# A change to a kernel

A Trainium2 kernel in Tile for eight cores. Each change is traced through the code before it is run; then its result is given, and at the end why.

## The inputs

From the reference program:

~~~python
kernel_name = 'mk_seq_postln_d1_jaxref_r8_3449e5'
~~~

The reference program's inputs, by name, type and shape, before any split over the cores:

~~~text
L0_attn_x: bfloat16 [2, 1024, 256]
L0_attn_Wq: bfloat16 [256, 256]
L0_attn_Wk: bfloat16 [256, 64]
L0_attn_Wv: bfloat16 [256, 64]
L0_attn_Wo: bfloat16 [256, 256]
L0_ffn_router_w: bfloat16 [8, 256]
L0_ffn_gate_up_proj: bfloat16 [8, 256, 1024]
L0_ffn_down_proj: bfloat16 [8, 512, 256]
L0_ffn_shared_gate_w: bfloat16 [256, 512]
L0_ffn_shared_up_w: bfloat16 [256, 512]
L0_ffn_shared_down_w: bfloat16 [512, 256]
~~~

## The kernel

This version passes the check below.

~~~python
from contextlib import ExitStack
import ml_dtypes
import numpy as np
import concourse.bass as bass
import concourse.tile as tile
from concourse import mybir
from concourse.replica_groups import get_cc_xor_peer_info
BF = mybir.dt.bfloat16
F32 = mybir.dt.float32
U32 = mybir.dt.uint32
I32 = mybir.dt.int32
OP = mybir.AluOpType
AF = mybir.ActivationFunctionType
AX = mybir.AxisListType
ET = mybir.EngineType
SLOPES = [2.0 ** (-0.5 * (i + 1)) for i in range(4)]
PAIRS = [
    [(0, 0, 128), (1, 0, 128)],
    [(2, 0, 128), (3, 0, 128)],
    [(1, 1, 128), (0, 1, 96)],
    [(2, 1, 128), (3, 1, 128)],
    [(3, 2, 128), (2, 2, 64)],
]
CAP = 64
QK2 = 6300.0
def input_shard_spec():
    return {"L0_attn_x": ("core_a", None, None)}
def _bf(a):
    return a.astype(ml_dtypes.bfloat16).astype(np.float64)
def _consts():
    c = np.zeros((8, 128, 32), np.float32)
    p = np.arange(128, dtype=np.float64)
    c[:, :, 0] = (np.arange(8) % 4 != 0).astype(np.float32)[:, None]
    c[:, :, 1] = 256.0 * (np.arange(8) % 4)[:, None] + p
    c[:, :, 2] = 1e-5
    c[:, :, 5:7] = -0.5
    c[:, :, 8:16] = 8.0 - np.arange(8)
    for g in range(4):
        c[:, 32 * g + 16 : 32 * g + 18, 3:5] = 1.0
        c[:, 32 * g + 18, 4] = -512.0 * SLOPES[g]
        c[:, 32 * g : 32 * g + 16, 16 + g] = 1.0
    return c
def _ktab():
    k = np.zeros((128, 512), np.float64)
    col = np.arange(512, dtype=np.float64)
    for g in range(4):
        v = 4.0 * SLOPES[g] * (col - 320)
        k[32 * g + 16] = _bf(v)
        k[32 * g + 17] = v - _bf(v)
        k[32 * g + 18] = 1.0
    return k.astype(ml_dtypes.bfloat16)
class _Slots:
    def __init__(self, pool, places):
        self.pool, self.places, self.n = pool, places, 0
    def tile(self, shape, dtype, name, tag):
        at = self.places[self.n % len(self.places)]
        self.n += 1
        return self.pool.tile(shape, dtype, name=f"{name}{tag}{self.n}", offset=at)
def kernel(tc, ins, outs):
    nc = tc.nc
    x = ins["L0_attn_x"]
    out = outs[0]
    V, S, G, T = nc.vector, nc.scalar, nc.gpsimd, nc.tensor
    cdram = nc.inline_tensor(_consts(), name="kconst")
    kdram = nc.inline_tensor(_ktab(), name="kbias")
    with ExitStack() as stack:
        P = stack.enter_context(tc.sbuf_pool(name="sb", bufs=1))
        W = stack.enter_context(tc.sbuf_pool(name="wk", bufs=3))
        PP = stack.enter_context(tc.psum_pool(name="ps", bufs=1))
        PS, PO, PM = _Slots(PP, (0, 4096)), _Slots(PP, (8192, 10240)), _Slots(PP, (12288, 14336))
        stack.enter_context(tc.manual_schedule(engines={ET.PE, ET.Activation, ET.DVE, ET.Pool, ET.SP}))
        wq = P.tile([128, 2, 256], BF, name="wq")
        wk = P.tile([128, 2, 64], BF, name="wk")
        wv = P.tile([128, 2, 64], BF, name="wv")
        wo = P.tile([128, 2, 256], BF, name="wo")
        rw = P.tile([8, 256], BF, name="rw")
        sgw = P.tile([128, 2, 512], BF, name="sgw")
        suw = P.tile([128, 2, 512], BF, name="suw")
        sdw = P.tile([128, 4, 256], BF, name="sdw")
        gu = P.tile([128, 8, 2, 1024], BF, name="gu")
        dn = P.tile([128, 8, 4, 256], BF, name="dn")
        xo = P.tile([128, 2, 256], BF, name="xo")
        xh = P.tile([128, 2, 256], BF, name="xh")
        cst = P.tile([128, 32], F32, name="cst")
        ktab = P.tile([128, 512], BF, name="ktab")
        kn = lambda ap: ap.rearrange("(n p) d -> p n d", p=128)
        nc.scalar.dma_start(out=wk[:], in_=kn(ins["L0_attn_Wk"]))
        nc.scalar.dma_start(out=wq[:], in_=kn(ins["L0_attn_Wq"]))
        nc.scalar.dma_start(out=ktab[:], in_=kdram[:, :])
        S.preload_act_table_set("exp_and_others")
        pid_sp = nc.sync.partition_id()
        r_sp = nc.sync.snap(pid_sp % 4)
        nc.sync.dma_start(out=xo[:], in_=kn(x[0, bass.ds(r_sp * 256, 256), :]))
        nc.sync.dma_start(out=cst[:], in_=cdram[bass.ds(pid_sp, 1)].rearrange("o p f -> (o p) f"))
        nc.sync.dma_start(out=xh[:], in_=kn(x[0, bass.ds(((r_sp + 3) % 4) * 256, 256), :]))
        nc.sync.dma_start(out=wv[:], in_=kn(ins["L0_attn_Wv"]))
        nc.sync.dma_start(out=wo[:], in_=kn(ins["L0_attn_Wo"]))
        nc.sync.dma_start(out=rw[:], in_=ins["L0_ffn_router_w"][:, :])
        nc.sync.dma_start(out=sgw[:], in_=kn(ins["L0_ffn_shared_gate_w"]))
        nc.sync.dma_start(out=suw[:], in_=kn(ins["L0_ffn_shared_up_w"]))
        nc.sync.dma_start(out=sdw[:], in_=kn(ins["L0_ffn_shared_down_w"]))
        for e in range(8):
            nc.sync.dma_start(out=gu[:, e], in_=kn(ins["L0_ffn_gate_up_proj"][e]))
            nc.sync.dma_start(out=dn[:, e], in_=kn(ins["L0_ffn_down_proj"][e]))
        ident = P.tile([128, 128], BF, name="ident")
        tri = P.tile([128, 128], BF, name="tri")
        upx = P.tile([128, 128], BF, name="upx")
        onesb = P.tile([128, 128], BF, name="onesb")
        G.memset(onesb[:], 1.0)
        G.affine_select(out=ident[:], in_=onesb[:], pattern=[[-1, 128]], compare_op=OP.is_equal, fill=0.0, base=0, channel_multiplier=1)
        G.affine_select(out=upx[:], in_=onesb[:], pattern=[[1, 128]], compare_op=OP.is_gt, fill=0.0, base=0, channel_multiplier=-1)
        G.affine_select(out=tri[:], in_=onesb[:], pattern=[[1, 128]], compare_op=OP.is_ge, fill=0.0, base=0, channel_multiplier=-1)
        io512 = P.tile([128, 512], BF, name="io512")
        G.iota(io512[:], pattern=[[1, 512]], base=-256, channel_multiplier=0, allow_small_or_imprecise_dtypes=True)
        eoff = P.tile([128, 8], BF, name="eoff")
        G.iota(eoff[:], pattern=[[CAP, 8]], base=-256, channel_multiplier=0, allow_small_or_imprecise_dtypes=True)
        junk = P.tile([128, 512], BF, name="junk")
        wqp = P.tile([128, 2, 4, 4, 32], BF, name="wqp")
        wkp = P.tile([128, 2, 4, 32], BF, name="wkp")
        wva = P.tile([128, 2, 4, 17], BF, name="wva")
        xT = P.tile([128, 2, 512], BF, name="xT")
        V.memset(junk[:].bitcast(U32), 0)
        V.memset(wkp[:].rearrange("p k g d -> p (k g d)").bitcast(U32), 0)
        V.memset(wqp[:].rearrange("p k j g d -> p (k j g d)").bitcast(U32), 0)
        V.memset(wva[:], 0.0)
        def warm(n, w=512):
            jp = PM.tile([128, 512], F32, name="jp", tag="m")
            for _ in range(n):
                T.matmul(jp[:, 0:w], onesb[:], junk[:, 0:w], start=True, stop=True)
        warm(7)
        V.tensor_copy(wkp[:, :, :, 0:16], wk[:].rearrange("p k (g d) -> p k g d", g=4))
        for k in range(2):
            V.tensor_copy(wqp[:, k, :, :, 0:16], wq[:, k, :].rearrange("p (g j d) -> p j g d", g=4, j=4))
        tps = []
        for xx in (xo, xh):
            tp = PO.tile([128, 2, 256], BF, name="tp", tag="o")
            for h in range(2):
                for n in range(2):
                    T.transpose(tp[:, h, n * 128 : n * 128 + 128], xx[:, n, h * 128 : h * 128 + 128], ident[:])
            tps.append(tp)
        V.tensor_copy(xT[:, :, 256:512], tps[0][:])
        S.copy(xT[:, :, 0:256], tps[1][:])
        kO = P.tile([128, 256], BF, name="kO")
        kH = P.tile([128, 256], BF, name="kH")
        qT = [P.tile([128, 4, 128], BF, name=f"qT{t}") for t in range(2)]
        def k_proj(pool, tag, lo):
            kps = pool.tile([128, 256], F32, name="kps", tag=tag)
            for k in range(2):
                T.matmul(kps[:], wkp[:, k].rearrange("p g d -> p (g d)"), xT[:, k, lo : lo + 256], start=k == 0, stop=k == 1)
            return kps
        def q_proj(pool, tag, t):
            qps = pool.tile([128, 4, 128], F32, name="qps", tag=tag)
            for j in range(4):
                for k in range(2):
                    T.matmul(qps[:, j, :], wqp[:, k, j].rearrange("p g d -> p (g d)"), xT[:, k, 256 + 128 * t : 384 + 128 * t], start=k == 0, stop=k == 1)
            return qps
        kps = k_proj(PM, "m", 256)
        V.tensor_tensor(kO[:], kps[:], ktab[:, 256:512], OP.add)
        qps = q_proj(PM, "m", 0)
        S.activation(qT[0][:], qps[:], AF.Identity, bias=cst[:, 3:4])
        rwT = P.tile([128, 2, 8], BF, name="rwT")
        rwc = P.tile([128, 2, 8], F32, name="rwc")
        rwp = P.tile([128, 2, 2, 8], BF, name="rwp")
        woT = P.tile([128, 2, 256], BF, name="woT")
        wrp = P.tile([128, 2, 2, 8], BF, name="wrp")
        def router_weights():
            rtp = PM.tile([128, 2, 8], BF, name="rtp", tag="m")
            for k in range(2):
                T.transpose(rtp[:, k, :], rw[:, k * 128 : k * 128 + 128], ident[0:8, 0:8])
            V.tensor_copy(rwT[:], rtp[:])
            wtp = PM.tile([128, 2, 256], BF, name="wtp", tag="m")
            for h in range(2):
                for n in range(2):
                    T.transpose(wtp[:, h, n * 128 : n * 128 + 128], wo[:, n, h * 128 : h * 128 + 128], ident[:])
            V.tensor_copy(woT[:], wtp[:])
            yield
            swp = PM.tile([128, 8], F32, name="swp", tag="m")
            for k in range(2):
                T.matmul(swp[:], onesb[:], rwT[:, k, :], start=k == 0, stop=k == 1)
            for k in range(2):
                V.scalar_tensor_tensor(rwc[:, k, :], swp[:], -1.0 / 256.0, rwT[:, k, :], OP.mult, OP.add)
            V.tensor_copy(rwp[:, 0], rwc[:])
            V.tensor_tensor(rwp[:, 1], rwc[:], rwp[:, 0], OP.subtract)
            yield
            wrs = PM.tile([128, 2, 8], F32, name="wrs", tag="m")
            for n in range(2):
                for h in range(2):
                    for w in range(2):
                        T.matmul(wrs[:, n, :], woT[:, h, n * 128 : n * 128 + 128], rwp[:, w, h, :], start=h + w == 0, stop=h + w == 2)
            V.tensor_copy(wrp[:, 0], wrs[:])
            V.tensor_tensor(wrp[:, 1], wrs[:], wrp[:, 0], OP.subtract)
            yield
        rwg = router_weights()
        kps = k_proj(PO, "o", 0)
        V.tensor_tensor(kH[:], kps[:], ktab[:, 0:256], OP.add)
        pts = {}
        first = [True, True]
        o = []
        o_bank = []
        vaH = P.tile([128, 2, 4, 17], BF, name="vaH")
        vaO = P.tile([128, 2, 4, 17], BF, name="vaO")
        G.memset(vaO[:], 1.0)
        G.tensor_copy(vaH[:], cst[:, 0:1, None, None].to_broadcast([128, 2, 4, 17]))
        def s_step(u):
            t, pr = divmod(u, 5)
            s = PS.tile([128, 1024], F32, name="s", tag="s")
            w = 0
            for g, d, nq in PAIRS[pr]:
                kb = 2 + t - d
                kk = (kH, kO)[kb // 2][32 * g : 32 * g + 32, (kb % 2) * 128 : (kb % 2) * 128 + 128]
                T.matmul(s[:, w : w + 4 * nq], kk, qT[t][32 * g : 32 * g + 32, :, 0:nq], start=True, stop=True)
                w += 4 * nq
            pt = W.tile([128, 1024], BF, name="pt", bufs=5)
            S.activation(pt[:, 0:w], s[:, 0:w], AF.Exp, scale=0.25)
            pts[u] = pt
        def mask(u):
            pv = pts[u][:].rearrange("p (n q) -> p n q", n=8)
            V.tensor_tensor(pv, pv, tri[:, None, :].to_broadcast([128, 8, 128]), OP.mult)
        def av_step(u):
            t, pr = divmod(u, 5)
            w = 0
            for g, d, nq in PAIRS[pr]:
                for j in range(4):
                    T.matmul(o[t][0:nq, 4 * g + j, :], pts[u][:, w : w + nq], (vaH, vaO)[(2 + t - d) // 2][:, (t - d) % 2, g, :], start=first[t], stop=pr == 4, skip_group_check=True)
                    first[t] = False
                    w += nq
        s_step(0)
        s_step(1)
        V.tensor_copy(wva[:, :, :, 0:16], wv[:].rearrange("p k (g d) -> p k g d", g=4))
        next(rwg)
        vps = PM.tile([128, 4, 4, 17], F32, name="vps", tag="m")
        for b in (2, 3, 0, 1):
            for k in range(2):
                T.matmul(vps[:, b].rearrange("p g d -> p (g d)"), xT[:, k, 128 * b : 128 * b + 128], wva[:, k].rearrange("p g d -> p (g d)"), start=k == 0, stop=k == 1)
        V.tensor_copy(vaO[:, :, :, 0:16], vps[:, 2:4, :, 0:16])
        s_step(2)
        qps = q_proj(PO, "o", 1)
        o_bank.append(PO.tile([128, 512], F32, name="o0", tag="o"))
        o.append(o_bank[0][:, 0:272].rearrange("p (h d) -> p h d", h=16))
        mask(0)
        V.tensor_scalar(qT[1][:], qps[:], cst[:, 4:5], None, OP.add)
        mask(1)
        V.tensor_scalar(vaH[:, :, :, 0:16], vps[:, 0:2, :, 0:16], cst[:, 0:1], None, OP.mult)
        o_bank.append(PO.tile([128, 512], F32, name="o1", tag="o"))
        o.append(o_bank[1][:, 0:272].rearrange("p (h d) -> p h d", h=16))
        strips = P.tile([128, 4], BF, name="strips")
        sqq = P.tile([128, 2, 512], BF, name="sqq")
        sqk = P.tile([128, 256], BF, name="sqk")
        G.tensor_copy(strips[:], cst[:, 16:20])
        G.tensor_tensor(sqk[:], kO[:], kO[:], OP.mult)
        for t in range(2):
            qf = qT[t][:].rearrange("p j q -> p (j q)")
            G.tensor_tensor(sqq[:, t, :], qf, qf, OP.mult)
        ev = [P.tile([128, 8, 256], BF, name=f"ev{t}") for t in range(2)]
        kall = P.tile([1, 8, 1], F32, name="kall")
        cc = stack.enter_context(
            tc.collective(replica_groups=[list(range(8))], shared_outs=[ev[0][:], ev[1][:], kall[:]], sems=7)
        )
        def logits_x(lg, t):
            for w in range(2):
                for k in range(2):
                    T.matmul(lg, xT[:, k, 256 + 128 * t : 384 + 128 * t], rwp[:, w, k, :], start=w + k == 0, stop=False)
        def logits_o(lg, oT):
            for w in range(2):
                for k in range(2):
                    T.matmul(lg, oT[:, k, :], wrp[:, w, k, :], start=False, stop=w + k == 2)
        st = P.tile([128, 2, V.BN_STATS_DIM], F32, name="st")
        mv = P.tile([128, 2, V.BN_AGGR_DIM], F32, name="mv")
        rs = [P.tile([128, 1], F32, name=f"rs{t}") for t in range(2)]
        nb = P.tile([128, 1], F32, name="nb")
        mx = [P.tile([128, 1], F32, name=f"mx{t}") for t in range(2)]
        mlg = [P.tile([128, 1], F32, name=f"mlg{t}") for t in range(2)]
        sc = [P.tile([128, 1], F32, name=f"sc{t}") for t in range(2)]
        oh = [P.tile([128, 8], BF, name=f"oh{t}") for t in range(2)]
        pos = [P.tile([128, 1], F32, name=f"pos{t}") for t in range(2)]
        pj = [P.tile([128, 8], F32, name=f"pj{t}") for t in range(2)]
        pm = [P.tile([128, 512], BF, name=f"pm{t}") for t in range(2)]
        x1b = [P.tile([128, 256], BF, name=f"x1b{t}") for t in range(2)]
        x1s = [P.tile([128, 256], BF, name=f"x1s{t}") for t in range(2)]
        x1T = [P.tile([128, 2, 128], BF, name=f"x1T{t}") for t in range(2)]
        rec = [P.tile([128, 16], F32, name=f"rec{t}") for t in range(2)]
        on = [P.tile([128, 16, 16], BF, name=f"on{t}") for t in range(2)]
        oT = [P.tile([128, 2, 128], BF, name=f"oT{t}") for t in range(2)]
        lgs, yps = {}, {}
        def rstd(dst, var):
            V.tensor_scalar(var, var, 1e-5, None, OP.add)
            G.tensor_tensor(dst, var, cst[:, 5:6], OP.pow)
        def c_norm(t):
            V.reciprocal(rec[t][:], o[t][:, :, 16])
            V.tensor_tensor(on[t][:], o[t][:, :, 0:16], rec[t][:, :, None].to_broadcast([128, 16, 16]), OP.mult)
        def c_lgx(t):
            lgs[t] = PM.tile([128, 8], F32, name="lg", tag="m")
            logits_x(lgs[t][:], t)
        def c_res(t):
            yps[t] = PO.tile([128, 256], F32, name=f"yps{t}", tag="o")
            T.matmul(yps[t][:], ident[:], xo[:, t, :], start=True, stop=False)
        def c_T(t):
            otp = PM.tile([128, 2, 128], BF, name="otp", tag="m")
            onf = on[t][:].rearrange("p h d -> p (h d)")
            for k in range(2):
                T.transpose(otp[:, k, :], onf[:, k * 128 : k * 128 + 128], ident[:])
            V.tensor_copy(oT[t][:], otp[:])
        def c_mm(t):
            logits_o(lgs[t][:], oT[t])
            for k in range(2):
                T.matmul(yps[t][:], oT[t][:, k, :], wo[:, k, :], start=False, stop=k == 1)
            V.tensor_reduce(mx[t][:], lgs[t][:], AX.X, OP.max)
            V.tensor_tensor(oh[t][:], lgs[t][:], mx[t][:].to_broadcast([128, 8]), OP.is_ge)
            V.bn_stats(st[:, t, :], yps[t][:])
            V.tensor_scalar(mlg[t][:], mx[t][:], 0.5, None, OP.mult)
            V.bn_aggr(mv[:, t, :], st[:, t, :])
            rstd(rs[t][:], mv[:, t, 1:2])
        pres = {}
        def c_pre(t):
            pres[t] = PM.tile([128, 8], F32, name="pre", tag="m")
            T.matmul(pres[t][:], onesb[0:1, :], eoff[0:1, :], start=True, stop=False)
            if t:
                T.matmul(pres[t][:], onesb[:], oh[0][:], start=False, stop=False)
            T.matmul(pres[t][:], upx[:], oh[t][:], start=False, stop=True)
        def c_pj(t):
            V.scalar_tensor_tensor(pj[t][:], pres[t][:], 1.0, oh[t][:], OP.mult, OP.mult, accum_out=pos[t][:])
        def c_pm(t):
            V.tensor_scalar(pm[t][:], io512[:], pos[t][:], None, OP.is_equal)
        def c_x1b(t):
            if t:
                V.tensor_scalar(x1b[t][:], yps[t][:], mv[:, t, 0:1], rs[t][:], OP.subtract, OP.mult)
            else:
                V.scalar_tensor_tensor(nb[:], mv[:, t, 0:1], -1.0, rs[t][:], OP.mult, OP.mult)
                S.activation(x1b[t][:], yps[t][:], AF.Identity, bias=nb[:], scale=rs[t][:])
        def c_x1s(t):
            V.tensor_scalar(sc[t][:], sc[t][:], 0.5, 0.5, OP.mult, OP.add)
            V.tensor_scalar(x1s[t][:], x1b[t][:], sc[t][:], None, OP.mult)
        def c_tanh(t):
            S.activation(sc[t][:], mlg[t][:], AF.Tanh, scale=rs[t][:])
        def c_x1T(t):
            xtp = PM.tile([128, 2, 128], BF, name="xtp", tag="m") if t else xtp0
            for k in range(2):
                T.transpose(xtp[:, k, :], x1b[t][:, k * 128 : k * 128 + 128], ident[:])
            S.copy(x1T[t][:], xtp[:])
        BANK = (0, 2048, 4096, 6144)
        shg, shu, sg, sa = {}, {}, {}, {}
        def sh_mm(t, name, w, bank, fs=range(4), into=None):
            ps = into or PP.tile([128, 4, 128], F32, name=f"{name}{t}", offset=BANK[bank])
            for f in fs:
                for k in range(2):
                    T.matmul(ps[:, f, :], w[:, k, f * 128 : f * 128 + 128], x1T[t][:, k, :], start=k == 0, stop=k == 1)
            return ps
        def sh_silu(t):
            sg[t] = W.tile([128, 4, 128], BF, name="sg")
            sa[t] = W.tile([128, 4, 128], BF, name="sa")
            S.activation(sg[t][:], shg[t][:], AF.Silu)
        def sh_mul(t):
            V.tensor_tensor(sa[t][:], shu[t][:], sg[t][:], OP.mult)
        ops = {}
        def sh_down(t):
            ops[t] = PO.tile([128, 256], F32, name=f"ops{t}", tag="o")
            T.matmul(ops[t][:], ident[:], x1b[t][:], start=True, stop=False, skip_group_check=True)
            for f in range(4):
                T.matmul(ops[t][:], sa[t][:, f, :], sdw[:, f, :], start=False, stop=False, skip_group_check=True)
        pmT = [P.tile([128, 4, 128], BF, name=f"pmT{t}") for t in range(2)]
        def pm_T(t, eng):
            ptp = PM.tile([128, 4, 128], BF, name="ptp", tag="m")
            for c in range(4):
                T.transpose(ptp[:, c, :], pm[t][:, c * 128 : c * 128 + 128], ident[:])
            eng(pmT[t][:], ptp[:])
        ys = [P.tile([128, 256], BF, name=f"ys{c}") for c in range(4)]
        eas = {}
        xsA = P.tile([128, 2, 128], BF, name="xsA")
        xsB = P.tile([128, 2, 384], BF, name="xsB")
        def gu_step(e, bank):
            gp = PM.tile([128, 2, 4, CAP], F32, name=f"gp{e}", tag="m") if bank is None else PP.tile([128, 2, 4, CAP], F32, name=f"gp{e}", offset=BANK[bank])
            for c in range(8):
                for k in range(2):
                    xk = xsA[:, k, e * CAP : e * CAP + CAP] if e < 2 else xsB[:, k, e * CAP - 128 : e * CAP - 64]
                    T.matmul(gp[:, c // 4, c % 4, :], gu[:, e, k, c * 128 : c * 128 + 128], xk, start=k == 0, stop=k == 1)
            eg = W.tile([128, 4, CAP], BF, name="eg")
            eas[e] = W.tile([128, 4, CAP], BF, name="ea", bufs=8)
            S.activation(eg[:], gp[:, 0], AF.Silu)
            V.tensor_tensor(eas[e][:], gp[:, 1], eg[:], OP.mult)
        def dn_step(pr, copy=S.copy):
            yp = PM.tile([128, 256], F32, name="yp", tag="m")
            for f in range(4):
                for el in range(2):
                    T.matmul(yp[el * 64 : el * 64 + 64, :], eas[2 * pr + el][:, f, :], dn[:, 2 * pr + el, f, :], start=f == 0, stop=f == 3, skip_group_check=True)
            copy(ys[pr][:], yp[:])
        def comb(c, t):
            T.matmul(ops[t][:], pmT[t][:, c, :], ys[c][:], start=False, stop=c == 3, skip_group_check=True)
        def fill_o(n, t=1):
            for _ in range(n):
                T.matmul(o_bank[t][:, 272:512], onesb[:], junk[:, 0:240], start=first[t], stop=False, skip_group_check=True)
        s_step(3)
        av_step(0)
        fill_o(3, 0)
        next(rwg)
        s_step(4)
        fill_o(1, 0)
        av_step(1)
        s_step(5)
        av_step(2)
        s_step(6)
        fill_o(2, 0)
        av_step(3)
        next(rwg)
        av_step(4)
        c_norm(0)
        mask(5)
        s_step(7)
        fill_o(2)
        c_lgx(0)
        s_step(8)
        c_T(0)
        c_res(0)
        mask(6)
        fill_o(2)
        c_mm(0)
        s_step(9)
        fill_o(1)
        av_step(5)
        fill_o(2)
        av_step(6)
        av_step(7)
        c_pre(0)
        c_x1b(0)
        c_tanh(0)
        c_pj(0)
        av_step(8)
        fill_o(1)
        av_step(9)
        xtp0 = PP.tile([128, 2, 128], BF, name="xtp0", offset=BANK[0])
        xps = PP.tile([128, 2, 512], F32, name="xps", offset=BANK[2])
        def fill(n):
            for _ in range(n):
                T.matmul(xps[:, 0, :], onesb[:], junk[:], start=True, stop=True)
        c_norm(1)
        fill(1)
        c_x1T(0)
        S.preload_act_table_set("silu_and_others")
        c_pm(0)
        c_lgx(1)
        fill(1)
        c_T(1)
        c_res(1)
        c_x1s(0)
        shg[0] = sh_mm(0, "shg", sgw, 1, (0, 1))
        c_mm(1)
        sh_mm(0, "shg", sgw, 1, (2, 3), shg[0])
        sh_silu(0)
        c_pre(1)
        c_pj(1)
        shu[0] = sh_mm(0, "shu", suw, 0)
        c_pm(1)
        sh_mul(0)
        for k in range(2):
            T.matmul(xps[:, k, :], x1s[0][:, k * 128 : k * 128 + 128], pm[0][:], start=True, stop=False)
        c_tanh(1)
        pm_T(0, S.copy)
        c_x1b(1)
        c_x1s(1)
        sh_down(0)
        c_x1T(1)
        pm_T(1, S.copy)
        for k in range(2):
            T.matmul(xps[:, k, :], x1s[1][:, k * 128 : k * 128 + 128], pm[1][:], start=False, stop=True)
        V.tensor_copy(xsA[:], xps[:, :, 0:128])
        S.copy(xsB[:], xps[:, :, 128:512])
        shg[1] = sh_mm(1, "shg", sgw, 1)
        gu_step(0, 0)
        sh_silu(1)
        gu_step(1, None)
        nps = PM.tile([128, 10, 4], F32, name="nps", tag="m")
        for t in range(2):
            for j in range(4):
                T.matmul(nps[:, 4 * t + j, :], sqq[:, t, j * 128 : j * 128 + 128], strips[:], start=True, stop=True)
            T.matmul(nps[:, 8 + t, :], sqk[:, 128 * t : 128 * t + 128], strips[:], start=True, stop=True)
        gm = P.tile([128, 2], BF, name="gm")
        V.tensor_reduce(gm[:, 0:1], nps[:, 0:8, :], AX.XY, OP.max)
        V.tensor_reduce(gm[:, 1:2], nps[:, 8:10, :], AX.XY, OP.max)
        shu[1] = sh_mm(1, "shu", suw, 3)
        sh_mul(1)
        gu_step(2, 1)
        gu_step(3, 0)
        sh_down(1)
        gu_step(4, 2)
        gu_step(5, 3)
        gtp = PM.tile([1, 512], F32, name="gtp", tag="m")
        for i in range(2):
            T.matmul(gtp[:, i * 128 : i * 128 + 128], gm[:, i : i + 1], ident[:], start=True, stop=True)
        for t in range(2):
            T.matmul(gtp[:, 256:264], onesb[:, 0:1], oh[t][:], start=t == 0, stop=t == 1)
        chk = P.tile([1, 4], F32, name="chk")
        kmx = P.tile([1, 1], F32, name="kmx")
        V.tensor_reduce(kmx[:], gtp[:, 128:256], AX.X, OP.max)
        V.tensor_reduce(chk[:, 0:1], gtp[:, 0:128], AX.X, OP.max)
        V.tensor_reduce(chk[:, 1:2], gtp[:, 256:264], AX.X, OP.max)
        V.tensor_reduce(chk[:, 2:3], gtp[:, 256:264], AX.X, OP.add)
        cc.remote_dma_broadcast_einops(kall[:], kmx[:], remote_sem=cc.sems[6], repeat="R p f -> S p R f")
        cc.wait_inc(cc.sems[6], 16, acquire=[kall[:]])
        km = P.tile([1, 8], F32, name="km")
        oki = P.tile([1, 1], I32, name="oki")
        G.tensor_scalar(km[:], kall[:, :, 0], chk[:, 0:1], QK2, OP.mult, OP.is_le)
        for n in (4, 2, 1):
            G.tensor_tensor(km[:, 0:n], km[:, 0:n], km[:, n : 2 * n], OP.mult)
        G.tensor_scalar(km[:, 1:2], chk[:, 1:2], float(CAP), km[:, 0:1], OP.is_le, OP.mult)
        G.tensor_scalar(oki[:], chk[:, 2:3], 256.0, km[:, 1:2], OP.is_equal, OP.mult)
        dn_step(0)
        dn_step(1)
        gu_step(6, 1)
        gu_step(7, 0)
        S.preload_act_table_set("natural_log_exp_and_others")
        for c in range(2):
            for t in range(2):
                comb(c, t)
        dn_step(2, V.tensor_copy)
        dn_step(3)
        for c in (2, 3):
            for t in range(2):
                comb(c, t)
        okv = nc.values_load(oki[:], min_val=0, max_val=1)
        def slow():
            xf = P.tile([128, 8, 256], BF, name="xf")
            xTf = P.tile([128, 2, 1024], BF, name="xTf")
            vf = P.tile([128, 8, 64], BF, name="vf")
            nc.sync.dma_start(out=xf[:], in_=kn(x[0]))
            for n in range(8):
                tp = PM.tile([128, 2, 128], BF, name="tpf", tag="m")
                for k in range(2):
                    T.transpose(tp[:, k, :], xf[:, n, k * 128 : k * 128 + 128], ident[:])
                V.tensor_copy(xTf[:, :, n * 128 : n * 128 + 128], tp[:])
            kTf = P.tile([128, 1024], BF, name="kTf")
            for c in range(2):
                kp = PM.tile([128, 512], F32, name="kpf", tag="m")
                for k in range(2):
                    T.matmul(kp[:], wkp[:, k].rearrange("p g d -> p (g d)"), xTf[:, k, 512 * c : 512 * c + 512], start=k == 0, stop=k == 1)
                V.tensor_copy(kTf[:, 512 * c : 512 * c + 512], kp[:])
            for n in range(8):
                vp = PM.tile([128, 64], F32, name="vpf", tag="m")
                for k in range(2):
                    T.matmul(vp[:], xTf[:, k, n * 128 : n * 128 + 128], wv[:, k, :], start=k == 0, stop=k == 1)
                V.tensor_copy(vf[:, n, :], vp[:])
            rel = P.tile([128, 1024], F32, name="rel")
            cm = P.tile([128, 1024], F32, name="cm")
            bias = P.tile([128, 1024], F32, name="bias")
            onf = P.tile([128, 2, 256], BF, name="onf")
            S.preload_act_table_set("natural_log_exp_and_others")
            for t in range(2):
                G.iota(rel[:], pattern=[[1, 1024]], base=-128 * t, channel_multiplier=0, allow_small_or_imprecise_dtypes=True)
                V.tensor_scalar(rel[:], rel[:], cst[:, 1:2], None, OP.subtract)
                V.tensor_scalar(cm[:], rel[:], 0.0, -1e30, OP.is_gt, OP.mult)
                for g in range(4):
                    V.scalar_tensor_tensor(bias[:], rel[:], SLOPES[g], cm[:], OP.mult, OP.add)
                    sp = 32 * g
                    for j in range(4):
                        s = PS.tile([128, 1024], F32, name="sf", tag="s")
                        for c in range(2):
                            T.matmul(s[:, 512 * c : 512 * c + 512], qT[t][sp : sp + 16, j, :], kTf[sp : sp + 16, 512 * c : 512 * c + 512], start=True, stop=True)
                        z = W.tile([128, 1024], F32, name="z")
                        m = W.tile([128, 1], F32, name="m")
                        l = W.tile([128, 1], F32, name="l")
                        pe = W.tile([128, 1024], BF, name="pe")
                        pT = W.tile([128, 8, 128], BF, name="pT")
                        V.scalar_tensor_tensor(z[:], s[:], 0.25, bias[:], OP.mult, OP.add)
                        V.tensor_reduce(m[:], z[:], AX.X, OP.max)
                        V.tensor_scalar(m[:], m[:], -1.0, None, OP.mult)
                        S.activation(pe[:], z[:], AF.Exp, bias=m[:], accum_out=l[:])
                        pp = PM.tile([128, 8, 128], BF, name="pp", tag="m")
                        for n in range(8):
                            T.transpose(pp[:, n, :], pe[:, n * 128 : n * 128 + 128], ident[:])
                        S.copy(pT[:], pp[:])
                        oo = PO.tile([128, 16], F32, name="oo", tag="o")
                        for n in range(8):
                            T.matmul(oo[:], pT[:, n, :], vf[:, n, 16 * g : 16 * g + 16], start=n == 0, stop=n == 7)
                        V.reciprocal(l[:], l[:])
                        V.tensor_scalar(onf[:, t, 64 * g + 16 * j : 64 * g + 16 * j + 16], oo[:], l[:], None, OP.mult)
            yf = [PS.tile([128, 256], F32, name=f"yf{t}", tag="s") for t in range(2)]
            oT = W.tile([128, 2, 128], BF, name="oTf")
            lf = P.tile([128, 2, 8], F32, name="lf")
            for t in range(2):
                otp = PM.tile([128, 2, 128], BF, name="otf", tag="m")
                for k in range(2):
                    T.transpose(otp[:, k, :], onf[:, t, k * 128 : k * 128 + 128], ident[:])
                V.tensor_copy(oT[:], otp[:])
                T.matmul(yf[t][:], ident[:], xo[:, t, :], start=True, stop=False)
                for k in range(2):
                    T.matmul(yf[t][:], oT[:, k, :], wo[:, k, :], start=False, stop=k == 1)
                lp = PM.tile([128, 8], F32, name="lp", tag="m")
                logits_x(lp[:], t)
                logits_o(lp[:], oT)
                V.tensor_copy(lf[:, t, :], lp[:])
            mx = P.tile([128, 2, 1], F32, name="mxf")
            mv = P.tile([128, 2, V.BN_AGGR_DIM], F32, name="mvf")
            st = P.tile([128, 2, V.BN_STATS_DIM], F32, name="stf")
            rs = P.tile([128, 2], F32, name="rsf")
            th = P.tile([128, 2], F32, name="thf")
            mlg = P.tile([128, 2], F32, name="mlgf")
            m8 = P.tile([128, 2, 1], F32, name="m8")
            w8 = P.tile([128, 2, 8], F32, name="w8")
            x1f = P.tile([128, 2, 256], BF, name="x1f")
            x1fT = P.tile([128, 2, 256], BF, name="x1fT")
            V.tensor_reduce(mx[:], lf[:], AX.X, OP.max)
            V.tensor_tensor(w8[:], lf[:], mx[:].to_broadcast([128, 2, 8]), OP.is_ge)
            V.tensor_tensor(w8[:], w8[:], cst[:, None, 8:16].to_broadcast([128, 2, 8]), OP.mult)
            V.tensor_reduce(m8[:], w8[:], AX.X, OP.max)
            V.tensor_tensor(w8[:], w8[:], m8[:].to_broadcast([128, 2, 8]), OP.is_equal)
            for t in range(2):
                V.bn_stats(st[:, t, :], yf[t][:])
                V.bn_aggr(mv[:, t, :], st[:, t, :])
            S.activation(rs[:], mv[:, :, 1], AF.Ln, bias=cst[:, 2:3])
            S.activation(rs[:], rs[:], AF.Exp, scale=-0.5)
            V.tensor_tensor(mlg[:], mx[:, :, 0], rs[:], OP.mult)
            S.activation(th[:], mlg[:], AF.Exp, scale=-1.0)
            V.tensor_scalar(th[:], th[:], 1.0, None, OP.add)
            V.reciprocal(th[:], th[:])
            xp = PM.tile([128, 2, 256], BF, name="xpf", tag="m")
            for t in range(2):
                V.tensor_scalar(x1f[:, t, :], yf[t][:], mv[:, t, 0:1], rs[:, t : t + 1], OP.subtract, OP.mult)
                V.tensor_scalar(w8[:, t, :], w8[:, t, :], th[:, t : t + 1], None, OP.mult)
                for k in range(2):
                    T.transpose(xp[:, k, t * 128 : t * 128 + 128], x1f[:, t, k * 128 : k * 128 + 128], ident[:])
            V.tensor_copy(x1fT[:], xp[:])
            S.preload_act_table_set("silu_and_others")
            ow = [PO.tile([128, 256], F32, name=f"ow{t}", tag="o") for t in range(2)]
            for t in range(2):
                T.matmul(ow[t][:], ident[:], x1f[:, t, :], start=True, stop=False, skip_group_check=True)
            for e in range(-1, 8):
                if e < 0:
                    xe = x1fT
                else:
                    xn = W.tile([128, 2, 256], BF, name="xn")
                    xe = W.tile([128, 2, 256], BF, name="xe")
                    xq = PM.tile([128, 2, 256], BF, name="xq", tag="m")
                    for t in range(2):
                        V.tensor_scalar(xn[:, t, :], x1f[:, t, :], w8[:, t, e : e + 1], None, OP.mult)
                        for k in range(2):
                            T.transpose(xq[:, k, t * 128 : t * 128 + 128], xn[:, t, k * 128 : k * 128 + 128], ident[:])
                    V.tensor_copy(xe[:], xq[:])
                for f in range(4):
                    hp = PS.tile([128, 2, 256], F32, name="hp", tag="s")
                    for u in range(2):
                        for k in range(2):
                            w = (sgw, suw)[u][:, k, f * 128 : f * 128 + 128] if e < 0 else gu[:, e, k, 512 * u + 128 * f : 512 * u + 128 * f + 128]
                            T.matmul(hp[:, u, :], w, xe[:, k, :], start=k == 0, stop=k == 1)
                    hg = W.tile([128, 256], BF, name="hg")
                    ha = W.tile([128, 256], BF, name="ha")
                    S.activation(hg[:], hp[:, 0, :], AF.Silu)
                    V.tensor_tensor(ha[:], hp[:, 1, :], hg[:], OP.mult)
                    for t in range(2):
                        T.matmul(ow[t][:], ha[:, t * 128 : t * 128 + 128], sdw[:, f, :] if e < 0 else dn[:, e, f, :], start=False, stop=e == 7 and f == 3, skip_group_check=True)
            S.preload_act_table_set("natural_log_exp_and_others")
            return ow
        x2 = [P.tile([128, 256], BF, name=f"x2{t}") for t in range(2)]
        ov = out[:].flatten_outer_dims().rearrange("(r n p) d -> n p r d", r=8, p=128)
        st2 = P.tile([128, 2, V.BN_STATS_DIM], F32, name="st2")
        mv2 = P.tile([128, 2, V.BN_AGGR_DIM], F32, name="mv2")
        rs2 = P.tile([128, 2], F32, name="rs2")
        nm2 = P.tile([128, 1], F32, name="nm2")
        def ln2(y):
            for t in range(2):
                V.bn_stats(st2[:, t, :], y[t][:])
                V.bn_aggr(mv2[:, t, :], st2[:, t, :])
            G.tensor_scalar(nm2[:], mv2[:, 1, 0:1], -1.0, None, OP.mult)
            for t in range(2):
                S.activation(rs2[:, t : t + 1], mv2[:, t, 1:2], AF.Ln, bias=cst[:, 2:3])
                S.activation(rs2[:, t : t + 1], rs2[:, t : t + 1], AF.Exp, scale=-0.5)
            V.tensor_scalar(x2[0][:], y[0][:], mv2[:, 0, 0:1], rs2[:, 0:1], OP.subtract, OP.mult)
            S.activation(nm2[:], nm2[:], AF.Identity, scale=rs2[:, 1:2])
            S.activation(x2[1][:], y[1][:], AF.Identity, bias=nm2[:], scale=rs2[:, 1:2])
        ln2(ops)
        with tc.If(okv == 0):
            ln2(slow())
        PIECES = [([1], 0), ([2, 3], 0), ([1], 1), ([4, 5, 6, 7], 0), ([2, 3], 1), ([4, 5, 6, 7], 1)]
        for arm in tc.SwitchCoreId([ET.Pool, ET.SP, ET.Activation], n=128):
            r = arm.logical % 8
            peer = lambda q: get_cc_xor_peer_info(arm.logical - r + q, q, node_id_4=arm.node_id_4)
            if r:
                to = peer(r)
                for t in range(2):
                    n = [i for i, (rr, tt) in enumerate(PIECES) if r in rr and t == tt][0]
                    cc.remote_dma(ev[t][:, r, :], x2[t][:], remote_sem=cc.sems[n], pid=to.peer_pid, routing_id=to.peer_routing_id, dma_engine_mask=to.peer_dma_mask)
            else:
                for t in range(2):
                    nc.scalar.dma_start(out=ov[t][:, 0:1], in_=x2[t][:, None, :])
                for n, (rr, t) in enumerate(PIECES):
                    inc = sum(peer(q).peer_dma_mask.bit_count() for q in rr)
                    sl = slice(rr[0], rr[-1] + 1)
                    cc.wait_inc(cc.sems[n], inc, acquire=[ev[t][:, sl, :]])
                    (nc.scalar if n == 2 else nc.sync).dma_start(out=ov[t][:, sl], in_=ev[t][:, sl, :])
~~~

## The check

Each version is built for the chip and then run in the instruction-level simulator with its race detector on. The run must end, and the outputs must be finite and agree with the reference within bounds. A version can fail by a data race, a semaphore race, a deadlock, NaN or inf, wrong values, a read of memory that it has not written, or a refusal by the build. The simulator fills memory that was never written with NaN and refuses most reads of bytes that still belong to an earlier tile. Tile gives a tile its slot at its first write; tiles of one tag take their slots in the order in which the code first writes them, while other ready work may be reordered; a deadlock over slots is found when the kernel is built. The race detector takes semaphore waits and drains, with what follows from them, as order. Queue order serves between TensorE's matmuls and transposes, except in the row-tile case below; on another engine it does not order a compute instruction's write after an earlier compute instruction's read, whatever the distance. It also counts as data races, when nothing orders them, two engines on one PSUM bank and 32-partition quadrant, reads included; two matmuls from different row tiles of one tiling mode into one bank and quadrant; and two Pool instructions in which different Q7 cores both read or both write the same 16 partitions, the cores being counted from each operand's start partition. A wait on an engine's compute instruction covers its earlier compute instructions. Most reads of SBUF or PSUM bytes last written under another tensor's name are refused, padding included.

## Change 1, to the kernel above

~~~diff
--- before.py
+++ after.py
@@ -285,8 +285,9 @@
         def rstd(dst, var):
             V.tensor_scalar(var, var, 1e-5, None, OP.add)
             G.tensor_tensor(dst, var, cst[:, 5:6], OP.pow)
-        def c_norm(t):
+        def c_rec(t):
             V.reciprocal(rec[t][:], o[t][:, :, 16])
+        def c_on(t):
             V.tensor_tensor(on[t][:], o[t][:, :, 0:16], rec[t][:, :, None].to_broadcast([128, 16, 16]), OP.mult)
         def c_lgx(t):
             lgs[t] = PM.tile([128, 8], F32, name="lg", tag="m")
@@ -309,10 +310,12 @@
             V.bn_stats(st[:, t, :], yps[t][:])
             V.tensor_scalar(mlg[t][:], mx[t][:], 0.5, None, OP.mult)
             V.bn_aggr(mv[:, t, :], st[:, t, :])
+        def c_rs(t):
             rstd(rs[t][:], mv[:, t, 1:2])
+        BANK = (0, 2048, 4096, 6144)
         pres = {}
         def c_pre(t):
-            pres[t] = PM.tile([128, 8], F32, name="pre", tag="m")
+            pres[t] = PM.tile([128, 8], F32, name="pre", tag="m") if t else PP.tile([128, 8], F32, name="pre0", offset=BANK[1])
             T.matmul(pres[t][:], onesb[0:1, :], eoff[0:1, :], start=True, stop=False)
             if t:
                 T.matmul(pres[t][:], onesb[:], oh[0][:], start=False, stop=False)
@@ -336,8 +339,7 @@
             xtp = PM.tile([128, 2, 128], BF, name="xtp", tag="m") if t else xtp0
             for k in range(2):
                 T.transpose(xtp[:, k, :], x1b[t][:, k * 128 : k * 128 + 128], ident[:])
-            S.copy(x1T[t][:], xtp[:])
-        BANK = (0, 2048, 4096, 6144)
+            (V.tensor_copy if t else S.copy)(x1T[t][:], xtp[:])
         shg, shu, sg, sa = {}, {}, {}, {}
         def sh_mm(t, name, w, bank, fs=range(4), into=None):
             ps = into or PP.tile([128, 4, 128], F32, name=f"{name}{t}", offset=BANK[bank])
@@ -398,75 +400,78 @@
         s_step(5)
         av_step(2)
         s_step(6)
-        fill_o(2, 0)
         av_step(3)
+        fill_o(1, 0)
+        s_step(7)
         next(rwg)
         av_step(4)
-        c_norm(0)
         mask(5)
-        s_step(7)
+        c_rec(0)
+        c_on(0)
         fill_o(2)
         c_lgx(0)
         s_step(8)
+        fill_o(2)
+        mask(6)
+        s_step(9)
+        S.preload_act_table_set("silu_and_others")
         c_T(0)
         c_res(0)
-        mask(6)
+        av_step(5)
         fill_o(2)
         c_mm(0)
-        s_step(9)
-        fill_o(1)
-        av_step(5)
-        fill_o(2)
         av_step(6)
         av_step(7)
-        c_pre(0)
-        c_x1b(0)
-        c_tanh(0)
-        c_pj(0)
         av_step(8)
-        fill_o(1)
+        fill_o(2)
         av_step(9)
         xtp0 = PP.tile([128, 2, 128], BF, name="xtp0", offset=BANK[0])
         xps = PP.tile([128, 2, 512], F32, name="xps", offset=BANK[2])
         def fill(n):
             for _ in range(n):
                 T.matmul(xps[:, 0, :], onesb[:], junk[:], start=True, stop=True)
-        c_norm(1)
+        c_rec(1)
+        c_rs(0)
+        c_on(1)
         fill(1)
-        c_x1T(0)
-        S.preload_act_table_set("silu_and_others")
-        c_pm(0)
         c_lgx(1)
-        fill(1)
+        c_pre(0)
         c_T(1)
         c_res(1)
-        c_x1s(0)
-        shg[0] = sh_mm(0, "shg", sgw, 1, (0, 1))
+        c_x1b(0)
+        c_pj(0)
+        c_tanh(0)
+        fill(1)
         c_mm(1)
-        sh_mm(0, "shg", sgw, 1, (2, 3), shg[0])
-        sh_silu(0)
+        c_x1T(0)
+        fill(1)
+        c_rs(1)
+        c_pm(0)
         c_pre(1)
         c_pj(1)
+        c_pm(1)
+        shg[0] = sh_mm(0, "shg", sgw, 1)
+        sh_silu(0)
+        c_x1s(0)
+        c_tanh(1)
         shu[0] = sh_mm(0, "shu", suw, 0)
-        c_pm(1)
-        sh_mul(0)
+        c_x1b(1)
+        c_x1s(1)
         for k in range(2):
             T.matmul(xps[:, k, :], x1s[0][:, k * 128 : k * 128 + 128], pm[0][:], start=True, stop=False)
-        c_tanh(1)
-        pm_T(0, S.copy)
-        c_x1b(1)
-        c_x1s(1)
-        sh_down(0)
-        c_x1T(1)
-        pm_T(1, S.copy)
         for k in range(2):
             T.matmul(xps[:, k, :], x1s[1][:, k * 128 : k * 128 + 128], pm[1][:], start=False, stop=True)
+        sh_mul(0)
         V.tensor_copy(xsA[:], xps[:, :, 0:128])
         S.copy(xsB[:], xps[:, :, 128:512])
+        pm_T(0, S.copy)
+        c_x1T(1)
+        gu_step(0, 0)
+        sh_down(0)
+        gu_step(1, None)
+        pm_T(1, S.copy)
         shg[1] = sh_mm(1, "shg", sgw, 1)
-        gu_step(0, 0)
         sh_silu(1)
-        gu_step(1, None)
         nps = PM.tile([128, 10, 4], F32, name="nps", tag="m")
         for t in range(2):
             for j in range(4):
~~~

### Trace

1. Hunks in order.
- H1 splits `c_norm` into `c_rec` (writes `rec[t]`) and `c_on` (writes `on[t]`).
- H2 moves `rstd` out of `c_mm` into `c_rs`. It moves `BANK` up and puts `pre[0]` at `BANK[1]` (byte 2048, bank 1) instead of a PM slot.
- H3 makes the `c_x1T(1)` evacuation a `V.tensor_copy`.
- H4 reorders the second half of attention, the layer-norm and routing steps, the shared expert and the first `gu_step` calls. The silu preload comes earlier and the fills move. PM, PO, PS, `pt` and banks 0 to 3 are touched.

2. H1 and H2 names. Does anything still call `c_norm`? Both calls are replaced by `c_rec(0)`/`c_on(0)` and `c_rec(1)`/`c_on(1)`. `BANK` is used by `c_pre`, `sh_mm`, `gu_step`, `xtp0` and `xps`, all of which run after its new line.

`rs[0]` is written by `c_rs(0)` before `c_x1b(0)` and `c_tanh(0)`. `rs[1]` is written by `c_rs(1)` before `c_tanh(1)` and `c_x1b(1)`. `mv[:, t, 1:2]` comes from `bn_aggr` in `c_mm(t)`, which precedes `c_rs(t)` both times. Every value has its writer ahead of it.

3. PM rotation, with even indices in bank 6 and odd in bank 7: jp 0, kps 1, qps 2, rtp 3, wtp 4, vps 5, swp 6, wrs 7, lg0 8, otp0 9. Formerly pre0 was 10; now lg1 is 10 (bank 6), otp1 11 (bank 7), pre1 12 (bank 6), ptp0 13, xtp1 14, gp1 15, ptp1 16, nps 17, gtp 18.

Does any tile need its slot before the previous holder's last use in program order? That would be a slot cycle where that last use waits, directly or through other work, on the newcomer.
- lg1 (10) follows lg0 (8), whose last read is `tensor_tensor(oh[0]...)` in `c_mm(0)`, before `c_lgx(1)`.
- pre1 (12) follows lg1, last read in `c_mm(1)`, before `c_pre(1)`.
- ptp0 (13) follows otp1, copied in `c_T(1)`.
- xtp1 (14) follows pre1, read by `c_pj(1)`.
- gp1 (15) follows ptp0, copied by `S.copy` in `pm_T(0, S.copy)`.
- ptp1 (16) follows xtp1, copied by the new `V.tensor_copy`.
- nps (17) follows gp1, whose two readers are inside `gu_step(1, None)`.

Had pre0 stayed in PM, it would have been index 11 here and otp1 12 in bank 6, while lg1 was still open. The move to bank 1 avoids that.

4. Bank 1. Who holds it before and after pre0? The last PS tile covering bytes 0 to 4095 is that of `s_step(8)`, read by the Exp inside that step. `s_step(9)` takes 4096 to 8191. So pre0's first matmul waits only on Exp 8, earlier in the code. Next is `shg[0] = sh_mm(0, "shg", sgw, 1)`, after `c_pj(0)`, pre0's only reader. No reader is left behind.

Row tiles: `s_step(8)` writes bank 1 from rows 96 to 127 (g = 3), and pre0 opens with a K=1 matmul on row 0. These are different row tiles in one bank, where queue order is not enough. The Exp 8 read lies between, with a wait on each side, so there is an order. pre0's four operands `onesb`, `eoff`, `upx` and `oh[0]` are written, and `start=True` clears the bits over its bank.

5. Banks 0, 2 and 3. xtp0 (bank 0) is first written in `c_x1T(0)`, after Exp 8, and copied by ACT there. `shu[0]` in bank 0 comes later. `gu_step(0, 0)` takes bank 0 after `sh_mul(0)` has read shu0, and `sh_mul(0)` is now above it. `shg[1]` in bank 1 follows `sh_silu(0)`.

xps (banks 2 and 3) is first written by `fill(1)` after Exp 9. All three fills precede the x1s product, whose `start=True` overwrites them. The two x1s loops are now adjacent, with no fill between, so the accumulation is whole. `pm[0]`, `pm[1]`, `x1s[0]` and `x1s[1]` are all written above them.

The `xsA` copy on V and `xsB` on ACT read the same banks. Tile serialises two engines on one bank within a tensor, and these copies belong to one tensor.

6. PO, banks 4 and 5: o0 in bank 4, o1 in bank 5, yps0 4, yps1 5, ops0 4, ops1 5. `c_res(0)` needs o0 free. Its readers `c_rec(0)` and `c_on(0)` precede, and no `fill_o(..., 0)` comes after them. The last is `fill_o(1, 0)`, before `av_step(4)`. `c_res(1)` comes after `c_on(1)`. `sh_down(0)` comes after `c_x1b(0)`, and `sh_down(1)` after `c_x1b(1)`.

Accumulation in o1: four `fill_o` matmuls run with `first[1]` True, each clearing the bank and writing zeros to columns 272 to 511. Then the first matmul of `av_step(5)` has `start=True`, clears again, and sets `first[1]` False. The later `fill_o(2)` calls use `start=False` with zero `junk`, so columns 0 to 271 are not disturbed.

yps0 is opened by `c_res(0)` before `av_step(5)`, which writes bank 5 only, so its bits survive until `c_mm(0)`.

7. `pt` has 5 buffers: step u reuses the slot of u-5. `s_step(7)` needs `av_step(2)`, and `s_step(9)` needs `av_step(4)`; both stand above. `mask(5)` and `mask(6)` run after `s_step(5)` and `s_step(6)`, and before `av_step(5)` and `av_step(6)`. Could `s_step(9)` ahead of `av_step(5)` lose a live pt? Tiles 5 to 9 fill exactly five slots. PS place 1 is freed by Exp 7 for step 9. This holds.

8. `next(rwg)` now follows `s_step(7)`. It is still the third call, and `wrp` is written before `logits_o` in `c_mm(0)`.

9. Table loads: silu is preloaded after Exp 9. The ACT work that follows is Identity, Copy, Tanh and Silu. The Trainium skill says the compiler back end puts a load before every activation that needs one, so Tanh costs time at worst. `c_tanh(1)` already ran under that set.

10. H3: xtp is bf16 in PSUM and `x1T[1]` is SBUF. VectorE may read any dtype from PSUM. Does yps0 meet two engines? V `bn_stats` leads through `bn_aggr`, `c_rs(0)` and `nb` to the ACT Identity, so the reads are ordered. `c_x1s(0)` on V waits for ACT's `sc[0]`, issued above.

11. Pool and collective: `c_rs` places the same `[128, 1]` pow on Pool. Nothing in the send or wait lines changes.

12. Weighing: no slot cycle, stale read or bank conflict was found. The riskiest new access is pre0 in bank 1, between the scores of step 8 and shg0. It is closed by Exp 8 in `s_step(8)` on one side and `c_pj(0)` standing before `sh_mm(0, "shg", sgw, 1)` on the other. The forecast is a pass.

Verdict before the run: it passes the check (chance of passing: 87 in 100).

### Result

The version passed the check.

## Why change 1 passed

A near version deadlocked:

~~~text
concourse.bass_interp.DeadlockException: Deadlock detected!
Tile otpm13_516 (needed by I-517, InstMatmult from kernel.py::302) is waiting for a slot of tag 'offset=12288 bytes=2048 bufs=1 align_bytes=32' of pool 'ps' (bufs=1); all of that tag's slots are held by lgm11_508.
If the tiles on a line above must be live at the same time, raise bufs= for their tag or give some of them another tag.
If tiles on the same bytes must be live at the same time, give one of them other bytes, for example with offset= or a larger ring window.
Core 0, ins I-518, InstMatmult from kernel.py::302 deadlocked waiting for instruction I-517, InstMatmult from kernel.py::302 to start in instruction I-518
[cut]
~~~

From that version to this one:

~~~diff
--- before.py
+++ after.py
@@ -313,7 +313,8 @@
         def c_rs(t):
             rstd(rs[t][:], mv[:, t, 1:2])
+        BANK = (0, 2048, 4096, 6144)
         pres = {}
         def c_pre(t):
-            pres[t] = PM.tile([128, 8], F32, name="pre", tag="m")
+            pres[t] = PM.tile([128, 8], F32, name="pre", tag="m") if t else PP.tile([128, 8], F32, name="pre0", offset=BANK[1])
             T.matmul(pres[t][:], onesb[0:1, :], eoff[0:1, :], start=True, stop=False)
             if t:
@@ -340,5 +341,4 @@
                 T.transpose(xtp[:, k, :], x1b[t][:, k * 128 : k * 128 + 128], ident[:])
             (V.tensor_copy if t else S.copy)(x1T[t][:], xtp[:])
-        BANK = (0, 2048, 4096, 6144)
         shg, shu, sg, sa = {}, {}, {}, {}
         def sh_mm(t, name, w, bank, fs=range(4), into=None):
~~~

`PM` has two 2048-byte slots, 12288 and 14336, taken in turn. The new order opens `c_lgx(1)` before `c_T(1)`, and `lgs[1]` stays live until `tensor_reduce(mx[t]...)` and `tensor_tensor(oh[t]...)` in `c_mm(1)`. Those reads come after `logits_o`, which needs the `oT[1]` that `c_T(1)` makes.

So at most one other `PM` tile may be opened between `c_lgx(1)` and those reads: it takes the other slot, and a second would return to lg1's. In the near version `c_pre(0)` stood between them and took a `PM` turn. The turns were then lg1 at 12288, pre0 at 14336 and otp1 at 12288 again.

The message shows exactly this: `otpm13_516` waits for `offset=12288`, held by `lgm11_508`. The tile otp waited for lg's release, which stands behind otp's own copy, so the cycle closed.

Here `if t else PP.tile([128, 8], F32, name="pre0", offset=BANK[1])` takes pre0 out of the rotation. Then otp1 takes 14336, last used by otp0 and already copied in `c_T(0)`. `BANK` moves up beside it.

Bank 1 is free for pre0. Its last holder is the score tile of `s_step(8)`, read by that step's Exp, and `c_pj(0)` reads pre0 before `sh_mm(0, "shg", sgw, 1)` writes there. The rotation rule comes from `_Slots`; the slot cycle comes from the message.

The trace in hindsight. The forecast was right. Step 3 decided it: it counted lg1 as 10 and otp1 as 11, and said that with pre0 left in `PM` otp1 would be 12 in bank 6 "while lg1 was still open". The near run confirms this: `_Slots` names from 1, so its `lgm11` and `otpm13` are the trace's 10 and 12. Step 4 gives the other half, bank 1 between Exp 8 and shg0. Step 9 leaned on the Trainium skill's statement that a load is placed before each activation needing one; which functions the silu set holds is not printed. The pass settles the doubts about bank 1, PM, PO and `pt` for this build and simulator; a chip run was not run.

To carry over. When a reordering opens a long-lived tile of a two-place rotation before others are allocated, number every later allocation and confirm that none returns to that tile's place before its last reader, especially where that reader depends on the newcomer. A tile moved to a fixed bank needs the bank's previous reader and next writer checked too.
